# A change to a kernel

A Trainium2 kernel in raw Bass. Each change is traced through the code before it is run; then its result is given, and at the end why.

## The inputs

From the reference program:

~~~python
kernel_name = 'mk_xattn_ffn_d1_seqx_r8_850fe9'
~~~

The reference program's inputs, by name, type and shape:

~~~text
x: float32 [32, 64, 128]
ctx_1024: float32 [32, 64, 128]
mask_BxS2_ff1: float32 [32, 64]
L0_xattn_Wq: float32 [8, 128, 128]
L0_xattn_Wk: float32 [8, 128, 128]
L0_xattn_Wv: float32 [8, 128, 128]
L0_xattn_Wo: float32 [1024, 128]
L0_xattn_W1: float32 [128, 256]
L0_xattn_b1: float32 [256]
L0_xattn_W2: float32 [256, 128]
L0_xattn_b2: float32 [128]
L0_xattn_gamma: float32 [2]
L0_xattn_beta: float32 [2]
L0_ffn_router_w: float32 [16, 128]
L0_ffn_bias: float32 [16]
L0_ffn_gate_w: float32 [16, 128, 128]
L0_ffn_up_w: float32 [16, 128, 128]
L0_ffn_down_w: float32 [16, 128, 128]
L0_ffn_sh_gate_w: float32 [128, 256]
L0_ffn_sh_up_w: float32 [128, 256]
L0_ffn_sh_down_w: float32 [256, 128]
~~~

## The kernel

This version passes the check below. Parts that the changes do not touch are left out, as marked.

~~~python
from contextlib import ExitStack
import concourse.bass as bass
import concourse.mybir as mybir
import numpy as np
F32 = mybir.dt.float32
F32R = mybir.dt.float32r
ALU = mybir.AluOpType
ACT = mybir.ActivationFunctionType
AX = mybir.AxisListType
P = 128
NB, SEQ = 32, 64
T = NB * SEQ
NT = T // P
CH = 4
TPC = NT // CH
CW = T // CH
BPC = NB // CH
NH = 8
HP = NH // 2
NF = 2
NSH = 2
NE = 16
NX = NSH + NE
NG, EPG = 4, 4
TOPK = 4
MARK, TAKEN = 3.0e38, -3.0e38
ROUTE_SCALE = 2.5
BIG = 1.0e30
EPS_IN, EPS_ATTN = 1e-5, 1e-14
SRING = 3
LAG = 4
STEPS = 2 * CH
FEW = 2 * STEPS
def build(nc, x, ctx_in, mask, wq, wk, wv, wo, w1, b1, w2, b2, gamma, beta,
          router_w, bias, gate_w, up_w, down_w, sh_gate, sh_up, sh_down, out):
    es = ExitStack()
    with es:
        es.enter_context(nc.allow_non_contiguous_dma(reason="two small vectors"))
        def sb(name, shape, dt=F32):
            return es.enter_context(nc.sbuf_tensor(name, shape, dt))
        def sem(name):
            return es.enter_context(nc.semaphore(name))
        x_all = sb("x_all", [P, NT, P])
        ctx_all = sb("ctx_all", [P, NT, P])
# ... lines 45 to 54 left out
        wv_in, wo_in = wvo_in[:, 0], wvo_in[:, 1]
        w1_in = sb("w1_in", [P, NF * P])
        w2_in = sb("w2_in", [P, NF, P])
        w_exp = sb("w_exp", [P, NX, 3 * P])
        ident = sb("ident", [P, P])
        neg_half = sb("neg_half", [P, TPC])
        wT = sb("wT", [P, 3, NH, P])
        qk_hi, qk_lo = sb("qk_hi", [P, NH, P], F32R), sb("qk_lo", [P, NH, P], F32R)
        vo_hi, vo_lo = sb("vo_hi", [P, NH * P], F32R), sb("vo_lo", [P, NH * P], F32R)
        ctx_now = sb("ctx_now", [P, TPC, P])
        xnT_hi, xnT_lo = sb("xnT_hi", [P, CW], F32R), sb("xnT_lo", [P, CW], F32R)
        cT_hi, cT_lo = sb("cT_hi", [P, CW], F32R), sb("cT_lo", [P, CW], F32R)
        cT_m = sb("cT_m", [P, CW + SEQ])
        q_T = sb("q_T", [P, BPC, NH, SEQ])
        v_o = [sb(f"v_o{i}", [P, NH, P]) for i in range(2)]
        sc_m = [sb(f"sc_m{i}", [P, 2, HP, SEQ]) for i in range(SRING)]
        prob = [sb(f"prob{i}", [P, HP, 2, SEQ]) for i in range(2)]
        nmax = [sb(f"nmax{i}", [P, 2 * HP]) for i in range(SRING)]
        esum = [sb(f"esum{i}", [P, 2 * HP]) for i in range(SRING)]
# ... lines 74 to 99 left out
        act_hi = [w[:].rearrange("p h k -> p (h k)")[:, i * CW:(i + 1) * CW] for w in (qk_hi, qk_lo) for i in range(2)]
        act_lo = [w[:, i * CW:(i + 1) * CW] for w in (vo_hi, vo_lo) for i in range(2)]
        comb_dram = nc.dram_tensor("comb_dram", [2, P, P], F32, kind="Internal").ap()
        BATCH = [(0, NT // 2), (NT // 2, NT // 2)]
# ... lines 104 to 114 left out
                def take(width):
                    nonlocal at
                    at += n * width
                    return room[:, at - n * width:at].rearrange("p (t e) -> p t e", e=width)
# ... lines 119 to 124 left out
        bank = [es.enter_context(nc.psum_tensor(f"bank{i}", [P, CW], F32)) for i in range(8)]
# ... lines 126 to 130 left out
        ld_x0, ld_x, ld_c0, ld_c = sem("ld_x0"), sem("ld_x"), sem("ld_c0"), sem("ld_c")
# ... lines 132 to 139 left out
        wT_done = [sem(f"wT_done{i}") for i in range(3)]
        fold_done = sem("fold_done")
        fold_hi, fold_lo = sem("fold_hi"), sem("fold_lo")
        stat_ready = [sem(f"stat_ready{i}") for i in range(4)]
        mean_var_ready = [sem(f"mean_var_ready{i}") for i in range(4)]
        var_ready = [sem(f"var_ready{i}") for i in range(4)]
        rstd_step = [sem(f"rstd_step{i}") for i in range(4)]
        rstd_ready = [sem(f"rstd_ready{i}") for i in range(4)]
        norm_ready = [sem(f"norm_ready{i}") for i in range(4)]
        ctx_now_ready, b2_beta_ready, x2_ready = sem("ctx_now_ready"), sem("b2_beta_ready"), sem("x2_ready")
        work_full = [sem(f"work_full{i}") for i in range(3)]
        work_free = [sem(f"work_free{i}") for i in range(3)]
        xnT_hi_ready, xnT_ready = sem("xnT_hi_ready"), sem("xnT_ready")
        cT_hi_ready, cT_lo_ready, cT_m_ready = sem("cT_hi_ready"), sem("cT_lo_ready"), sem("cT_m_ready")
        sc_full, sc_taken, max_ready = sem("sc_full"), sem("sc_taken"), sem("max_ready")
        sub_ready, exp_ready, sum_ready, rsum_ready = sem("sub_ready"), sem("exp_ready"), sem("sum_ready"), sem("rsum_ready")
        prob_ready, t_full, prob_T_ready = sem("prob_ready"), sem("t_full"), sem("prob_T_ready")
        av_full, y_ready = sem("av_full"), sem("y_ready")
        post_full, post_free = sem("post_full"), sem("post_free")
# ... lines 159 to 168 left out
        act_hi_ready, act_lo_ready = sem("act_hi_ready"), sem("act_lo_ready")
        acc_copied = [sem(f"acc_copied{i}") for i in range(CH)]
        out_turned, out_ready, stored = sem("out_turned"), sem("out_ready"), sem("stored")
        fold_bank = [bank[6], bank[7], bank[3], bank[4]]
        USES = 2 + NH + 2 * TPC
        per_slot = USES // 3
        assert USES % 3 == 0
        QUERY, VALUE = 2, 2 + NH
        def nth_use(c, k):
            return c * per_slot + (k // 3 + 1)
        FIRST = [(0, 0), (0, 1), (1, 0), (1, 1), (2, 0), (2, 1), (3, 0), (3, 1),
                 (0, 2), (1, 2), (0, 3), (1, 3), (2, 2), (2, 3), (3, 2), (3, 3)]
        LATER = [(i, c) for i in range(2) for c in range(CH)]
        def early(j):
            return isinstance(j, int) and j == 0
        def weighted(n):
            return not (isinstance(n, int) and n < FEW and FIRST[n][0] < NSH)
        def weighed_count(n):
            return n + 1 - (sum(not weighted(m) for m in range(n + 1)) if isinstance(n, int) else NSH * CH)
        POSTS = 4
        def post_count(c, k):
            return c * POSTS + k
# ... lines 191 to 197 left out
        def _(sp):
            sp.dma_start(x_all[:, 0:TPC, :], x_t[:, 0:TPC, :]).then_inc(ld_x0, 16)
            sp.dma_start(wv_in, wv.rearrange("h d v -> d h v")).then_inc(ld_wv, 16)
            sp.dma_start(ctx_all[:, 0:TPC, :], c_t[:, 0:TPC, :]).then_inc(ld_c0, 16)
            sp.dma_start(wo_in, wo.rearrange("(h v) d -> v h d", v=P)).then_inc(ld_wo, 16)
            sp.dma_start(mask_row[:], mask.rearrange("b s -> (b s)").partition_broadcast(P)).then_inc(ld_mask, 16)
            sp.dma_start(small_in[0:NE, :], router_w).then_inc(ld_small, 16)
            sp.dma_start(small_in[NE:NE + NF, :], b1.rearrange("(j f) -> j f", f=P)).then_inc(ld_small, 16)
            sp.dma_start(x_all[:, TPC:, :], x_t[:, TPC:, :]).then_inc(ld_x, 16)
            sp.dma_start(ctx_all[:, TPC:, :], c_t[:, TPC:, :]).then_inc(ld_c, 16)
            sp.dma_start(gam[:], gamma.partition_broadcast(P)).then_inc(ld_vec, 16)
            sp.dma_start(bet[:], beta.partition_broadcast(P)).then_inc(ld_vec, 16)
            sp.dma_start(b2_row[:], b2.partition_broadcast(P)).then_inc(ld_vec, 16)
            sp.dma_start(bias_row[:], bias.partition_broadcast(P)).then_inc(ld_vec, 16)
            sp.dma_start(w1_in[:], w1).then_inc(ld_ffn, 16)
            sp.dma_start(w2_in[:], w2.rearrange("(j f) d -> f j d", f=P)).then_inc(ld_ffn, 16)
            for i, w in enumerate((sh_gate, sh_up)):
                sp.dma_start(w_exp[:, 0:NSH, i * P:(i + 1) * P], w.rearrange("d (e f) -> d e f", f=P)).then_inc(ld_exp, 16)
            sp.dma_start(w_exp[:, 0:NSH, 2 * P:], sh_down.rearrange("(e f) d -> f e d", f=P)).then_inc(ld_exp, 16)
            sp.dma_start(w_exp[:, NSH:, 0:P], gate_w.rearrange("e d f -> d e f")).then_inc(ld_exp, 16)
            sp.dma_start(w_exp[:, NSH:, P:2 * P], up_w.rearrange("e d f -> d e f")).then_inc(ld_exp, 16)
            sp.dma_start(w_exp[:, NSH:, 2 * P:], down_w.rearrange("e f d -> f e d")).then_inc(ld_exp, 16)
            rows = comb_dram.rearrange("a n p -> (a n) p")
            by_expert = comb_dram.rearrange("a (t e) p -> e (a t) p", e=NE)
            def to_all(e, t0, tn):
                return by_expert[bass.ds(e, 1), t0:t0 + tn].rearrange("e t p -> (e t) p").partition_broadcast(P)
            for b, (t0, tn) in enumerate(BATCH):
                sp.wait_ge(comb_T_ready, b + 1)
                sp.dma_start(rows[t0 * NE:(t0 + tn) * NE], comb_T[0:tn * NE, b, :]).then_inc(comb_stored, 16)
                sp.wait_ge(comb_stored, 16 * (b + 1))
                for i in range(2):
                    sp.dma_start(comb[i][:, t0 * P:(t0 + tn) * P].rearrange("p (t n) -> p t n", n=P),
                                 to_all(i, t0, tn)).then_inc(comb_loaded[i], 16)
            def load_combine(j, i, used):
                sp.wait_ge(weighed_ready, used)
                sp.dma_start(comb[i].rearrange("p (t n) -> p t n", n=P),
                             to_all(j * 2 + (i - NSH), 0, NT)).then_inc(comb_loaded[i], 16)
            for i in range(2):
                load_combine(2, i, weighed_count(FIRST.index((2 + i, CH - 1))))
            with sp.Fori(3, NX // 2) as j:
                load_combine(j, 0, weighed_count(j * STEPS - CH - 1))
                load_combine(j, 1, weighed_count(j * STEPS - 1))
            for c in range(CH):
                sp.wait_ge(out_ready, c + 1)
                sp.dma_start(out_t[:, c * TPC:(c + 1) * TPC, :],
                             x2[:, c * TPC:(c + 1) * TPC, :]).then_inc(stored, 16)
            sp.wait_ge(stored, 16 * CH)
        @block.gpsimd
        def _(pool):
            def inverse_root(n, c):
                pool.wait_ge(var_ready[n], c + 1)
                if n in (1, 2):
                    pool.tensor_tensor(rstd[n][:], var_eps[n][:], neg_half[:], ALU.pow).then_inc(rstd_step[n], 1)
                    pool.wait_ge(rstd_step[n], c + 1)
                    pool.tensor_scalar(rstd_g[n][:], rstd[n][:], gam[:, n - 1:n], None,
                                       ALU.mult).then_inc(rstd_ready[n], 1)
                else:
                    pool.tensor_tensor(rstd[n][:], var_eps[n][:], neg_half[:], ALU.pow).then_inc(rstd_ready[n], 1)
            def subtract_max(c, p):
                i = (c * TPC + p) % SRING
                pool.wait_ge(max_ready, c * TPC + (p + 1))
                pool.tensor_tensor(sc_m[i][:], sc_m[i][:],
                                   nmax[i][:].rearrange("p (b h) -> p b h", h=HP).unsqueeze(3)
                                   .to_broadcast([P, 2, HP, SEQ]), ALU.add).then_inc(sub_ready, 1)
            def normalise_probs(c, p):
                i = (c * TPC + p) % SRING
                pool.wait_ge(rsum_ready, c * TPC + (p + 1))
                if not (c == 0 and p < 2):
                    pool.wait_ge(t_full, c * TPC + (p - 1))
                pool.tensor_tensor(prob[p % 2][:].rearrange("p h b t -> p b h t"), sc_m[i][:],
                                   rsum[i][:].rearrange("p (b h) -> p b h", h=HP).unsqueeze(3)
                                   .to_broadcast([P, 2, HP, SEQ]), ALU.mult).then_inc(prob_ready, 1)
            def add_b2(c):
                pool.wait_ge(norm_ready[1], c + 1)
                if c:
                    pool.wait_ge(norm_ready[2], c)
                pool.tensor_tensor(x1_b2[:], x1[:], b2_beta[:].unsqueeze(1).to_broadcast([P, TPC, P]),
                                   ALU.add).then_inc(x1_b2_ready, 1)
            def add_beta(c):
                pool.wait_ge(norm_ready[0], c + 1)
                now = x_all[:, c * TPC:(c + 1) * TPC, :]
                pool.tensor_scalar(now, now, bet[:, 1:2], None, ALU.add).then_inc(x_beta_ready, 1)
            pool.memset(ident[:], 1.0).then_inc(const_step, 1)
            pool.wait_ge(const_step, 1)
            pool.affine_select(out=ident[:], in_=ident[:], compare_op=ALU.is_equal, fill=0.0, base=0,
# ... lines 283 to 295 left out
            pool.wait_ge(ld_vec, 64)
            pool.tensor_scalar(b2_beta[:], b2_row[:], bet[:, 0:1], None, ALU.add).then_inc(b2_beta_ready, 1)
            pool.wait_ge(b2_beta_ready, 1)
            def split_lo(part, e, slot):
                a, b = (0, 2 * P) if part == "gu" else (2 * P, 3 * P)
                hi, lo = (gu_hi_ready, gu_lo_ready) if part == "gu" else (dn_hi_ready, dn_lo_ready)
                pool.wait_ge(hi, e + 1)
                pool.tensor_tensor(we_lo[slot][:, a:b], w_exp[:, bass.ds(e, 1), a:b].rearrange("p e n -> p (e n)"),
                                   we_hi[slot][:, a:b].bitcast(F32), ALU.subtract).then_inc(lo, 1)
            for c in range(CH + 1):
                now, last, before = c < CH, c >= 1, c >= 2
                if last:
                    normalise_probs(c - 1, 3)
                if before:
                    inverse_root(2, c - 2)
                if last:
                    add_beta(c - 1)
                if before and now:
                    for part in ("gu", "dn"):
                        split_lo(part, c - 2, c - 2)
                if c == CH:
                    for e in (2, 3):
                        for part in ("gu", "dn"):
                            split_lo(part, e, e)
                if before and now:
                    inverse_root(3, c - 2)
                if now:
                    subtract_max(c, 0)
                if last:
                    inverse_root(1, c - 1)
                if not now:
                    break
                subtract_max(c, 1)
# ... lines 329 to 337 left out
            def weigh(j, k):
                n = j * STEPS + k
                i, c = (FIRST if early(j) else LATER)[k]
                pool.wait_ge(s_u_ready, n + 1)
                pool.wait_ge(act_lo_ready, n - 1)
                if early(j):
                    i -= NSH
                    if c in (0, CH // 2):
                        pool.wait_ge(comb_loaded[i], 16 if c == 0 else 32)
                elif c == 0:
                    pool.wait_ge(comb_loaded[i], j * 16 + 16)
                pool.tensor_tensor(act[k % 2], s_u[k % 2], comb[i][:, c * CW:(c + 1) * CW], ALU.mult).then_inc(weighed_ready, 1)
            def experts(j, last):
                for k in range(STEPS):
                    if k == 0:
                        split_lo("gu", j * 2 + 1, 1)
                    if k == 3:
                        split_lo("dn", j * 2, 0)
                    if k == 4 and not last:
                        split_lo("gu", j * 2 + 2, 0)
                    if k == 5:
                        split_lo("dn", j * 2 + 1, 1)
                    weigh(j, k)
            add_b2(CH - 1)
            inverse_root(3, CH - 2)
            for k in range(FEW):
                if weighted(k):
                    weigh(0, k)
                if k == 5:
                    inverse_root(2, CH - 1)
                if k == 6:
                    inverse_root(3, CH - 1)
                if 8 <= k < 12:
                    pool.wait_ge(act_lo_ready, k)
                    pool.wait_ge(act_hi_ready, k + 1)
                    pool.tensor_tensor(act_lo[k % 4], act[k % 2], act_hi[k % 4].bitcast(F32),
                                       ALU.subtract).then_inc(act_lo_ready, 1)
                if k == 13:
                    split_lo("gu", 4, 0)
            with pool.Fori(2, NX // 2 - 1) as j:
                experts(j, False)
            experts(NX // 2 - 1, True)
        @block.scalar
        def _(a):
            a.dma_start(wqk_in[:, 0], wq.rearrange("h d k -> d h k")).then_inc(ld_wq, 16)
            a.dma_start(wqk_in[:, 1], wk.rearrange("h d k -> d h k")).then_inc(ld_wk, 16)
            def copy_ctx(c):
                if c:
                    a.wait_ge(work_full[1], nth_use(c - 1, 1))
                a.copy(ctx_now[:], ctx_all[:, bass.ts(c, TPC), :]).then_inc(ctx_now_ready, 1)
            def xnT_high(c):
                a.wait_ge(work_full[0], nth_use(c, 0))
                if c:
                    a.wait_ge(work_full[(VALUE - 1) % 3], nth_use(c - 1, VALUE - 1))
                a.copy(xnT_hi[:], work[0][:]).then_inc(xnT_hi_ready, 1)
            def cT_high(c):
                a.wait_ge(work_full[1], nth_use(c, 1))
                if c:
                    a.wait_ge(work_full[(USES - 1) % 3], nth_use(c - 1, USES - 1))
                a.copy(cT_hi[:], work[1][:]).then_inc(cT_hi_ready, 1)
            def query(c, h):
                k = QUERY + h
                a.wait_ge(work_full[k % 3], nth_use(c, k))
                if h == 0 and c:
                    a.wait_ge(sc_full, c * TPC)
                a.copy(q_T[:, :, h, :], work[k % 3][:].rearrange("p (b s) -> p b s", s=SEQ)
                       ).then_inc(work_free[k % 3], 1)
            def value(c, p):
                if not (c == 0 and p < 2):
                    a.wait_ge(av_full, c * TPC + (p - 1))
                for j in range(2):
                    k = VALUE + 2 * p + j
                    a.wait_ge(work_full[k % 3], nth_use(c, k))
                    a.copy(v_o[p % 2][:, j * HP:(j + 1) * HP, :].rearrange("p h d -> p (h d)"),
                           work[k % 3][:]).then_inc(work_free[k % 3], 1)
            def exponent(c, p):
                a.wait_ge(sub_ready, c * TPC + (p + 1))
                i = (c * TPC + p) % SRING
                a.activation(sc_m[i][:], sc_m[i][:], ACT.Exp).then_inc(exp_ready, 1)
            def spread(c, p):
                a.wait_ge(t_full, c * TPC + (p + 1))
                if not (c == 0 and p < 2):
                    a.wait_ge(av_full, c * TPC + (p - 1))
                for s in range(2):
                    rows = slice(s * SEQ, (s + 1) * SEQ)
                    last = a.copy(prob_T[p % 2][rows, :, s, :],
                                  t_bank[rows, :].rearrange("p (h s) -> p h s", s=SEQ))
                last.then_inc(prob_T_ready, 1)
            def turn_x1(c):
                a.wait_ge(post_full, c * POSTS + 1)
                a.activation(x1_T[:], post_bank[:], ACT.Identity, bias=bet[:, 0:1]).then_inc(post_free, 1)
            def hidden(c, j):
                a.wait_ge(post_full, c * POSTS + (2 + j))
                a.activation(hid[:, j, :], post_bank[:], ACT.Relu,
                             bias=small_T[:, NE + j:NE + j + 1]).then_inc(post_free, 1)
            def xm_high(c):
                a.wait_ge(xm_full, c + 1)
                if c:
                    a.wait_ge(mT_lo_ready, c)
                    a.wait_ge(logits_full, c)
                a.copy(xm_T[:], xm_bank[c][:]).then_inc(xm_T_ready, 1)
                a.wait_ge(xm_T_ready, c + 1)
                a.copy(mT_hi[:, bass.ts(c, CW)], xm_T[:]).then_inc(mT_hi_ready, 1)
            def fold_high(i):
                a.wait_ge(fold_done, i + 1)
                hi, half = (qk_hi, qk_hi, vo_hi, vo_hi)[i], i % 2
                dst = hi[:, half * HP:(half + 1) * HP, :].rearrange("p h d -> p (h d)") if i < 2 else \
                    hi[:, half * CW:(half + 1) * CW]
                a.copy(dst, fold_bank[i][:]).then_inc(fold_hi, 1)
            def router_sigmoid(b):
                t0, tn = BATCH[b]
                a.wait_ge(logits_ready, (t0 + tn) // TPC)
                if b == 0:
                    a.activation(scratch[b].score, logits[:, t0:t0 + tn, :], ACT.Exp, scale=-1.0).then_inc(sigmoid_ready, 1)
                else:
                    a.activation(scratch[b].score, logits[:, t0:t0 + tn, :], ACT.Sigmoid).then_inc(sigmoid_ready, 1)
            def split_hi(part, e, slot):
                a0, b0 = (0, 2 * P) if part == "gu" else (2 * P, 3 * P)
                hi = gu_hi_ready if part == "gu" else dn_hi_ready
                a.copy(we_hi[slot][:, a0:b0],
                       w_exp[:, bass.ds(e, 1), a0:b0].rearrange("p e n -> p (e n)")).then_inc(hi, 1)
            for i in range(3):
                a.wait_ge(w_turned, 2 * i + 1)
                a.copy(wT[:, i, 0:HP, :].rearrange("p h d -> p (h d)"), bank[2 * i][:]).then_inc(wT_done[i], 1)
                if i == 1:
                    a.wait_ge(ld_c0, 16)
                    copy_ctx(0)
            for i in range(2):
                fold_high(i)
            for c in range(CH + 1):
                now, last, before = c < CH, c >= 1, c >= 2
                if last:
                    spread(c - 1, 2)
                if now:
                    xnT_high(c)
                    cT_high(c)
                if c == 0:
# ... lines 475 to 477 left out
                    a.wait_ge(small_zero, 1)
                    a.copy(small_T[:, 0:NE + NF], t_bank[:, 0:NE + NF]).then_inc(small_done, 1)
                    a.wait_ge(small_done, 1)
                    a.wait_ge(zero_done, 1)
# ... lines 482 to 505 left out
                exponent(c, 2)
                if last:
                    hidden(c - 1, 0)
                value(c, 2)
                if last:
                    hidden(c - 1, 1)
                spread(c, 1)
                exponent(c, 3)
                value(c, 3)
                if c + 1 < CH:
                    if c == 0:
                        a.wait_ge(ld_c, 16)
                    copy_ctx(c + 1)
                if c:
                    if c == 1:
                        a.wait_ge(ld_exp, 6 * 16)
                    for part in ("gu", "dn"):
                        split_hi(part, c - 1, c - 1)
            def gate(j, k):
                n = j * STEPS + k
                a.wait_ge(h_full, n + 1)
                if not (early(j) and k < 2):
                    a.wait_ge(s_u_ready, n - 1)
                a.activation(silu[k % 2], h_bank[k % 2][:], ACT.Silu).then_inc(silu_ready, 1)
            def act_high(j, k):
                n = j * STEPS + k
                if weighted(n):
                    a.wait_ge(weighed_ready, weighed_count(n))
                else:
                    a.wait_ge(s_u_ready, n + 1)
                if not (early(j) and k < 4):
                    a.wait_ge(down_full, n - 3)
                a.copy(act_hi[k % 4], act[k % 2]).then_inc(act_hi_ready, 1)
            def experts(j, last):
                for k in range(STEPS):
# ... lines 541 to 551 left out
                        split_hi("dn", j * 2 + 1, 1)
                    gate(j, k)
                    act_high(j, k - 1)
            for k in range(FEW):
                gate(0, k)
                if k == 2:
                    turn_x1(CH - 1)
                if k == 3:
                    hidden(CH - 1, 0)
                if k == 4:
                    hidden(CH - 1, 1)
                if k == 9:
                    xm_high(CH - 1)
                    router_sigmoid(1)
                if 1 <= k <= 12:
                    act_high(0, k - 1)
                if k == 5:
                    xm_high(CH - 2)
                if k == 14:
                    act_high(0, 12)
                    a.wait_ge(u_full, FIRST.index((0, CH - 1)) + 1)
                    split_hi("gu", 4, 0)
                if k == 15:
                    act_high(0, 13)
# ... lines 576 to 580 left out
            for c in range(0, CH, 2):
                a.wait_ge(down_full, NX * CH - CH + c + 1)
                a.copy(q_flat[:, c * CW:(c + 1) * CW], acc[c][:]).then_inc(acc_copied[c], 1)
        @block.vector
        def _(v):
            def statistics(n, c, src):
                for t in range(TPC):
                    last = v.bn_stats(stat[n][:, t, :], src[:, t, :])
                last.then_inc(stat_ready[n], 1)
                v.wait_ge(stat_ready[n], c + 1)
                for t in range(TPC):
                    last = v.bn_aggr(mean_var[n][:, t, :], stat[n][:, t, :])
                last.then_inc(mean_var_ready[n], 1)
                v.wait_ge(mean_var_ready[n], c + 1)
                v.tensor_scalar(var_eps[n][:], mean_var[n][:, :, 1], EPS_ATTN if n in (1, 2) else EPS_IN, None,
                                ALU.add).then_inc(var_ready[n], 1)
            def normalise(n, c, src):
                v.wait_ge(rstd_ready[n], c + 1)
                by = rstd_g if n in (1, 2) else rstd
                for t in range(TPC):
                    last = v.tensor_scalar(cen[n][:, t, :], src[:, t, :], mean_var[n][:, t, 0:1], by[n][:, t:t + 1],
                                           ALU.subtract, ALU.mult)
                last.then_inc(norm_ready[n], 1)
            def tokens(t, c):
                return t[:, c * TPC:(c + 1) * TPC, :]
            def residual(c):
                normalise(2, c, z)
                v.wait_ge(norm_ready[2], c + 1)
                v.wait_ge(x_beta_ready, c + 1)
                v.tensor_tensor(tokens(x2, c), ffn_n[:], tokens(x_beta, c), ALU.add).then_inc(x2_ready, 1)
                v.wait_ge(x2_ready, c + 1)
            def xnT_low(c):
                v.wait_ge(xnT_hi_ready, c + 1)
                v.tensor_tensor(xnT_lo[:], work[0][:], xnT_hi[:].bitcast(F32), ALU.subtract).then_inc(work_free[0], 1)
# ... lines 615 to 623 left out
            def query(c, h):
                k = QUERY + h
                v.wait_ge(work_full[k % 3], nth_use(c, k))
                v.tensor_copy(q_T[:, :, h, :], work[k % 3][:].rearrange("p (b s) -> p b s", s=SEQ)
                              ).then_inc(work_free[k % 3], 1)
# ... lines 629 to 650 left out
            def add_ctx(c, p):
                v.wait_ge(av_full, c * TPC + (p + 1))
                tile = y[:, bass.ds(c * TPC + p, 1), :].rearrange("p o d -> p (o d)")
                v.tensor_tensor(tile, av_bank[:, 0:P], tile, ALU.add).then_inc(y_ready, 1)
            def add_ffn(c):
                v.wait_ge(post_full, c * POSTS + 4)
                v.wait_ge(x1_b2_ready, c + 1)
                v.tensor_tensor(z[:], post_bank[:].rearrange("p (t d) -> p t d", d=P), x1_b2[:],
                                ALU.add).then_inc(post_free, 1)
                v.wait_ge(post_free, post_count(c, 4))
            def xm_low(c):
                v.wait_ge(mT_hi_ready, c + 1)
                v.tensor_tensor(mT_lo[:, bass.ts(c, CW)], xm_T[:], mT_hi[:, bass.ts(c, CW)].bitcast(F32),
                                ALU.subtract).then_inc(mT_lo_ready, 1)
            def take_logits(c):
                v.wait_ge(logits_full, c + 1)
                v.tensor_copy(logits[:, bass.ts(c, TPC), :],
                              xm_bank[c][:].rearrange("p (t n) -> p t n", n=P)[:, :, 0:NE]).then_inc(logits_ready, 1)
            def fold_low(i):
                v.wait_ge(fold_hi, i + 1)
                half = i % 2
                dst, src = (w[:, half * HP:(half + 1) * HP, :].rearrange("p h d -> p (h d)") if i < 2 else
                            w[:, half * CW:(half + 1) * CW] for w in ((qk_lo, qk_hi) if i < 2 else (vo_lo, vo_hi)))
                v.tensor_tensor(dst, fold_bank[i][:], src.bitcast(F32), ALU.subtract).then_inc(fold_lo, 1)
# ... lines 675 to 687 left out
            def done(ins):
                steps[0] += 1
                ins.then_inc(route_step, 1)
                v.wait_ge(route_step, steps[0])
            def by_token(t, b, n):
                t0, tn = BATCH[b]
                return t[:, t0:t0 + tn].unsqueeze(2).to_broadcast([P, tn, n])
            def bias_scores(b):
                r = scratch[b]
                v.wait_ge(sigmoid_ready, b + 1)
                if b == 0:
                    done(v.tensor_scalar(r.m_tmp, r.score, 1.0, None, ALU.add))
                    done(v.reciprocal(r.score, r.m_tmp))
                v.memset(r.choice[:, :, NE:], MARK)
                done(v.tensor_tensor(r.biased, r.score, bias_row[:].unsqueeze(1).to_broadcast([P, r.n, NE]), ALU.add))
            def group_scores(b):
                r = scratch[b]
                s4 = r.biased.rearrange("p t (g n) -> p t g n", n=EPG)
                v.tensor_tensor(r.pair_sum[:, :, :, 0:3], s4[:, :, :, 0:3], s4[:, :, :, 1:4], ALU.add)
                v.tensor_tensor(r.pair_sum[:, :, :, 3:5], s4[:, :, :, 0:2], s4[:, :, :, 2:4], ALU.add)
                done(v.tensor_tensor(r.pair_sum[:, :, :, 5:6], s4[:, :, :, 0:1], s4[:, :, :, 3:4], ALU.add))
                done(v.tensor_reduce(r.g_score, r.pair_sum, AX.X, ALU.max))
            def keep_groups(b):
                r = scratch[b]
                mine = r.g_score.unsqueeze(3).to_broadcast([P, r.n, NG, NG])
                other = r.g_score.unsqueeze(2).to_broadcast([P, r.n, NG, NG])
                before = lower[:].unsqueeze(1).to_broadcast([P, r.n, NG, NG])
                if b == 0:
                    v.wait_ge(const_step, 4)
                v.tensor_tensor(r.gg_a, other, mine, ALU.is_gt)
                done(v.tensor_tensor(r.gg_b, other, mine, ALU.is_equal))
                done(v.tensor_tensor(r.gg_b, r.gg_b, before, ALU.mult))
                done(v.tensor_tensor(r.gg_a, r.gg_a, r.gg_b, ALU.add))
                done(v.tensor_reduce(r.g_rank, r.gg_a, AX.X, ALU.add))
                drop = r.g_rank.unsqueeze(3).to_broadcast([P, r.n, NG, EPG])
                less = r.g_less.unsqueeze(3).to_broadcast([P, r.n, NG, EPG])
                v.tensor_scalar(r.g_less, r.g_rank, 1.5, -1.0, ALU.is_gt, ALU.mult)
                done(v.scalar_tensor_tensor(r.m_tmp.rearrange("p t (g n) -> p t g n", n=EPG), drop, 1.5,
                                            r.biased.rearrange("p t (g n) -> p t g n", n=EPG), ALU.is_lt, ALU.mult))
                done(v.tensor_tensor(r.choice[:, :, 0:NE].rearrange("p t (g n) -> p t g n", n=EPG),
                                     r.m_tmp.rearrange("p t (g n) -> p t g n", n=EPG), less, ALU.add))
            def keep_experts(b):
                r = scratch[b]
                t0, tn = BATCH[b]
                for t in range(tn):
                    last = v.max(top8[:, t0 + t, :], r.choice[:, t, 0:NE])
                done(last)
                done(v.memset(top8[:, t0:t0 + tn, TOPK:], MARK))
                for t in range(tn):
                    last = v.match_replace(r.taken[:, t, :], top8[:, t0 + t, :], r.choice[:, t, :], TAKEN)
                done(last)
            def combine(b):
                r = scratch[b]
                t0, tn = BATCH[b]
                total = w_sum[:, t0:t0 + tn]
                done(v.scalar_tensor_tensor(r.kept_score, r.taken[:, :, 0:NE], TAKEN, r.score,
                                            ALU.is_equal, ALU.mult))
                done(v.tensor_reduce(total, r.kept_score, AX.X, ALU.add))
                done(v.tensor_scalar(total, total, 1e-20, None, ALU.add))
                done(v.reciprocal(w_inv[:, t0:t0 + tn], total))
                v.scalar_tensor_tensor(comb_w[:, t0:t0 + tn, :], r.kept_score, ROUTE_SCALE, by_token(w_inv, b, NE),
                                       ALU.mult, ALU.mult).then_inc(route_done, 1)
            def take_combine(b):
                rows = BATCH[b][1] * NE
                v.wait_ge(comb_turned, b + 1)
                v.tensor_copy(comb_T[0:rows, b, :], comb_bank[b][0:rows, 0:P]).then_inc(comb_T_ready, 1)
            for c in range(CH + 1):
# ... lines 755 to 799 left out
                if c == 0:
                    v.wait_ge(ld_x, 16)
                    v.wait_ge(ld_c, 16)
                if c + 1 < CH:
                    statistics(0, c + 1, tokens(x_all, c + 1))
# ... lines 805 to 819 left out
            def gate_up(j, k):
# ... lines 821 to 823 left out
                if not weighted(n):
                    if k >= 2:
                        v.wait_ge(act_lo_ready, n - 1)
                    v.tensor_tensor(act[k % 2], u_bank[k % 2][:], silu[k % 2], ALU.mult).then_inc(s_u_ready, 1)
                    return
                if weighted(n - 2):
                    v.wait_ge(weighed_ready, weighed_count(n - 2))
                v.tensor_tensor(s_u[k % 2], u_bank[k % 2][:], silu[k % 2], ALU.mult).then_inc(s_u_ready, 1)
            def act_low(j, k):
                n = j * STEPS + k
                v.wait_ge(act_hi_ready, n + 1)
                v.tensor_tensor(act_lo[k % 4], act[k % 2], act_hi[k % 4].bitcast(F32),
                                ALU.subtract).then_inc(act_lo_ready, 1)
            last = CH - 1
            for k in range(FEW):
                gate_up(0, k)
                if k == 0:
                    take_combine(0)
                    normalise(1, last, tokens(y, last))
                if k == 1:
                    residual(last - 1)
                if k == 2:
                    statistics(3, last - 1, tokens(x2, last - 1))
                if k == 3:
                    act_low(0, 2)
                    normalise(3, last - 1, tokens(x2, last - 1))
                if k == 5:
                    add_ffn(last)
                    statistics(2, last, z)
                    act_low(0, 4)
                    xm_low(last - 1)
                if k == 6:
                    take_logits(last - 1)
                    residual(last)
                    statistics(3, last, tokens(x2, last))
                    act_low(0, 5)
                if k == 8:
                    act_low(0, 7)
                if k == 9:
                    xm_low(last)
                    take_logits(last)
                    bias_scores(1)
                    group_scores(1)
                if k == 10:
                    keep_groups(1)
                if k == 11:
                    keep_experts(1)
                    combine(1)
                    take_combine(1)
                if 1 <= k < 8 and k not in (3, 5, 6):
                    act_low(0, k - 1)
                if k == 7:
                    normalise(3, last, tokens(x2, last))
                if k == 14:
                    v.wait_ge(act_lo_ready, 12)
                    act_low(0, 12)
                if k == 15:
                    act_low(0, 13)
                    act_low(0, 14)
            with v.Fori(2, NX // 2) as j:
                for k in range(STEPS):
                    gate_up(j, k)
                    act_low(j, k - 1)
            act_low(NX // 2, -1)
            for c in range(1, CH, 2):
                v.wait_ge(down_full, NX * CH - CH + c + 1)
                v.tensor_copy(q_flat[:, c * CW:(c + 1) * CW], acc[c][:]).then_inc(acc_copied[c], 1)
            for c in range(CH):
                v.wait_ge(out_turned, c + 1)
                v.tensor_tensor(x2[:, c * TPC:(c + 1) * TPC, :], (h_bank + u_bank)[c][:].rearrange("p (t d) -> p t d", d=P),
                                x2[:, c * TPC:(c + 1) * TPC, :], ALU.add).then_inc(out_ready, 1)
        @block.tensor
        def _(pe):
            def three(dst, w_hi, w_lo, m_hi, m_lo, start, stop):
                pe.matmul(dst, w_hi, m_hi, start=start, stop=False)
                pe.matmul(dst, w_hi, m_lo, start=False, stop=False)
                return pe.matmul(dst, w_lo, m_hi, start=False, stop=stop)
            def work_bank(c, k):
                if not (c == 0 and k < 3):
                    pe.wait_ge(work_free[k % 3], nth_use(c, k) - 1)
                return work[k % 3]
            def turn_xn(c):
                w = work_bank(c, 0)
                pe.wait_ge(norm_ready[0], c + 1)
                for t in range(TPC):
                    last = pe.transpose(w[:, t * P:(t + 1) * P], xn[:, t, :], ident[:])
                last.then_inc(work_full[0], 1)
            def turn_ctx(c):
                w = work_bank(c, 1)
                pe.wait_ge(ctx_now_ready, c + 1)
                for t in range(TPC):
                    last = pe.transpose(w[:, t * P:(t + 1) * P], ctx_now[:, t, :], ident[:])
                last.then_inc(work_full[1], 1)
            def queries(c, heads):
                pe.wait_ge(work_free[0], nth_use(c, 0))
                for h in heads:
                    k = QUERY + h
                    w = work_bank(c, k)
                    three(w[:], qk_hi[:, h, :], qk_lo[:, h, :], xnT_hi[:], xnT_lo[:], True, True
                          ).then_inc(work_full[k % 3], 1)
            def values(c, p):
                if p == 0:
                    pe.wait_ge(cT_lo_ready, c + 1)
                tok = slice(p * P, (p + 1) * P)
                for j in range(2):
                    k = VALUE + 2 * p + j
                    w = work_bank(c, k)
                    cols = slice(j * CW, (j + 1) * CW)
                    three_moving(w[:], cT_hi[:, tok], cT_lo[:, tok], vo_hi[:, cols], vo_lo[:, cols]
                                 ).then_inc(work_full[k % 3], 1)
            def three_moving(dst, w_hi, w_lo, m_hi, m_lo):
                return three(dst, w_hi, w_lo, m_hi, m_lo, True, True)
            def scores(c, p):
                if p == 0:
                    for k in range(VALUE - 3, VALUE):
                        pe.wait_ge(work_free[k % 3], nth_use(c, k))
                    pe.wait_ge(work_free[1], nth_use(c, 1))
                if not (c == 0 and p == 0):
                    pe.wait_ge(sc_taken, c * TPC + p)
# ... lines 943 to 968 left out
            def post_bank_for(c, k):
                pe.wait_ge(post_free, post_count(c, k))
            def turn_x1(c):
                pe.wait_ge(norm_ready[1], c + 1)
                if 0 < c < CH - 1:
                    pe.wait_ge(logits_ready, c)
                if c == CH - 1:
                    post_bank_for(c, 0)
                for t in range(TPC):
                    last = pe.transpose(post_bank[:, t * P:(t + 1) * P], x1[:, t, :], ident[:])
                last.then_inc(post_full, 1)
            def ffn_up(c, j):
                post_bank_for(c, 1 + j)
                pe.matmul(post_bank[:], w1_in[:, j * P:(j + 1) * P], x1_T[:],
                          start=True, stop=True).then_inc(post_full, 1)
            def ffn_down(c):
                post_bank_for(c, 3)
                for t in range(TPC):
                    for j in range(NF):
                        last = pe.matmul(post_bank[:, t * P:(t + 1) * P], hid[:, j, t * P:(t + 1) * P],
                                         w2_in[:, j, :], start=(j == 0), stop=(j == NF - 1))
                last.then_inc(post_full, 1)
            def turn_xm(c):
                if c == CH - 2:
                    pe.wait_ge(work_free[2], nth_use(CH - 1, USES - 1))
                    pe.wait_ge(comb_T_ready, 1)
                else:
                    post_bank_for(c, POSTS)
                pe.wait_ge(norm_ready[3], c + 1)
                for t in range(TPC):
                    last = pe.transpose(xm_bank[c][:, t * P:(t + 1) * P], xm[:, t, :], ident[:])
                last.then_inc(xm_full, 1)
            def route(c):
                pe.wait_ge(xm_T_ready, c + 1)
                for t in range(TPC):
                    last = pe.matmul(xm_bank[c][:, t * P:(t + 1) * P], xm_T[:, t * P:(t + 1) * P], small_T[:],
                                     start=True, stop=True)
                last.then_inc(logits_full, 1)
# ... lines 1007 to 1083 left out
            def turn_combine(b):
                t0, tn = BATCH[b]
                pe.wait_ge(route_done, b + 1)
                if b == 0:
                    pe.wait_ge(work_free[2], nth_use(CH - 1, USES - 1))
                else:
                    pe.wait_ge(logits_ready, CH)
                pe.transpose(comb_bank[b][0:tn * NE, 0:P], comb_w[:, t0:t0 + tn, :].rearrange("p t e -> p (t e)"),
                             ident[:]).then_inc(comb_turned, 1)
            def up(j, k):
                n = j * STEPS + k
# ... lines 1095 to 1106 left out
                three(u_bank[k % 2][:], we_hi[i][:, P:2 * P], we_lo[i][:, P:2 * P], mT_hi[:, cols], mT_lo[:, cols],
                      True, True).then_inc(u_full, 1)
            def down(j, k, stop=False):
                n = j * STEPS + k
                if isinstance(j, int) and n < FEW:
                    i, c = FIRST[n]
                    pe.wait_ge(dn_lo_ready, i + 1)
                else:
                    i, c = LATER[k]
                    if c == 0:
                        pe.wait_ge(dn_lo_ready, j * 2 + (i + 1) - (2 if k < 0 else 0))
                pe.wait_ge(act_lo_ready, n + 1)
                start = isinstance(j, int) and n < FEW and i == 0
                three(acc[c][:], we_hi[i][:, 2 * P:], we_lo[i][:, 2 * P:], act_hi[k % 4], act_lo[k % 4],
                      start, stop).then_inc(down_full, 1)
            for k in range(FEW):
                up(0, k)
                if k == 0:
                    attend(CH - 1, TPC - 1)
                    turn_combine(0)
                    pe.wait_ge(y_ready, NT)
                if k == 2:
                    turn_x1(CH - 1)
                if k == 3:
                    ffn_up(CH - 1, 0)
                if k == 4:
                    ffn_up(CH - 1, 1)
                if k == 5:
                    ffn_down(CH - 1)
                if k == 12:
                    pe.wait_ge(logits_ready, CH - 1)
                if k == 9:
                    turn_xm(CH - 1)
                if LAG <= k < 14 and k != 10:
                    down(0, k - LAG)
                if k == 5:
                    turn_xm(CH - 2)
                if k == 6:
                    route(CH - 2)
                if k == 9:
                    route(CH - 1)
                    down(0, 6)
                if k == 13:
                    turn_combine(1)
                    pe.wait_ge(comb_T_ready, 2)
                    down(0, 10)
                    down(0, 11)
            for k in range(STEPS):
                up(2, k)
                down(2, k - LAG)
            with pe.Fori(3, NX // 2) as j:
# ... lines 1158 to 1169 left out
_INS = ['x', 'ctx_1024', 'mask_BxS2_ff1', 'L0_xattn_Wq', 'L0_xattn_Wk', 'L0_xattn_Wv', 'L0_xattn_Wo', 'L0_xattn_W1',
# ... lines 1171 to 1173 left out
def kernel(**inputs):
# ... lines 1175 to 1178 left out
    for name in _INS:
        a = np.ascontiguousarray(inputs[name])
        arrays[f"in_{name}"] = a
        args.append(nc.dram_tensor(f"in_{name}", a.shape, mybir.dt.from_np(a.dtype), kind="ExternalInput").ap())
    args.append(nc.dram_tensor("out_x", (NB, SEQ, P), F32, kind="ExternalOutput").ap())
# ... lines 1184 to 1187 left out
~~~

## The check

Each version is built for the chip and then run in the instruction-level simulator with its race detector on. The run must end, and the outputs must be finite and agree with the reference within bounds. A version can fail by a data race, a semaphore race, a deadlock, NaN or inf, wrong values, a read of memory that it has not written, or a refusal by the build. The simulator fills memory that was never written with NaN and refuses most reads of bytes that still belong to an earlier tile.

## Change 1, to the kernel above

~~~diff
--- before.py
+++ after.py
@@ -61,7 +61,6 @@
         wT = sb("wT", [P, 3, NH, P])
         qk_hi, qk_lo = sb("qk_hi", [P, NH, P], F32R), sb("qk_lo", [P, NH, P], F32R)
         vo_hi, vo_lo = sb("vo_hi", [P, NH * P], F32R), sb("vo_lo", [P, NH * P], F32R)
-        ctx_now = sb("ctx_now", [P, TPC, P])
         xnT_hi, xnT_lo = sb("xnT_hi", [P, CW], F32R), sb("xnT_lo", [P, CW], F32R)
         cT_hi, cT_lo = sb("cT_hi", [P, CW], F32R), sb("cT_lo", [P, CW], F32R)
         cT_m = sb("cT_m", [P, CW + SEQ])
@@ -146,7 +145,7 @@
         rstd_step = [sem(f"rstd_step{i}") for i in range(4)]
         rstd_ready = [sem(f"rstd_ready{i}") for i in range(4)]
         norm_ready = [sem(f"norm_ready{i}") for i in range(4)]
-        ctx_now_ready, b2_beta_ready, x2_ready = sem("ctx_now_ready"), sem("b2_beta_ready"), sem("x2_ready")
+        b2_beta_ready, x2_ready = sem("b2_beta_ready"), sem("x2_ready")
         work_full = [sem(f"work_full{i}") for i in range(3)]
         work_free = [sem(f"work_free{i}") for i in range(3)]
         xnT_hi_ready, xnT_ready = sem("xnT_hi_ready"), sem("xnT_ready")
@@ -178,6 +177,7 @@
             return c * per_slot + (k // 3 + 1)
         FIRST = [(0, 0), (0, 1), (1, 0), (1, 1), (2, 0), (2, 1), (3, 0), (3, 1),
                  (0, 2), (1, 2), (0, 3), (1, 3), (2, 2), (2, 3), (3, 2), (3, 3)]
+        POOL_LOW = (0, 1, 2, 3, 8, 9, 10, 11)
         LATER = [(i, c) for i in range(2) for c in range(CH)]
         def early(j):
             return isinstance(j, int) and j == 0
@@ -308,15 +308,14 @@
                     normalise_probs(c - 1, 3)
                 if before:
                     inverse_root(2, c - 2)
-                if last:
+                if last and now:
                     add_beta(c - 1)
                 if before and now:
                     for part in ("gu", "dn"):
                         split_lo(part, c - 2, c - 2)
                 if c == CH:
-                    for e in (2, 3):
-                        for part in ("gu", "dn"):
-                            split_lo(part, e, e)
+                    for part in ("gu", "dn"):
+                        split_lo(part, 2, 2)
                 if before and now:
                     inverse_root(3, c - 2)
                 if now:
@@ -358,20 +357,29 @@
                     if k == 5:
                         split_lo("dn", j * 2 + 1, 1)
                     weigh(j, k)
-            add_b2(CH - 1)
-            inverse_root(3, CH - 2)
+            def act_low(k):
+                if k:
+                    pool.wait_ge(act_lo_ready, k)
+                pool.wait_ge(act_hi_ready, k + 1)
+                pool.tensor_tensor(act_lo[k % 4], act[k % 2], act_hi[k % 4].bitcast(F32),
+                                   ALU.subtract).then_inc(act_lo_ready, 1)
+            for part in ("gu", "dn"):
+                split_lo(part, 3, 3)
             for k in range(FEW):
+                if k == 2:
+                    add_b2(CH - 1)
+                if k == 3:
+                    inverse_root(3, CH - 2)
                 if weighted(k):
                     weigh(0, k)
-                if k == 5:
+                if k in POOL_LOW:
+                    act_low(k)
+                if k == 3:
+                    add_beta(CH - 1)
+                if k == 4:
                     inverse_root(2, CH - 1)
                 if k == 6:
                     inverse_root(3, CH - 1)
-                if 8 <= k < 12:
-                    pool.wait_ge(act_lo_ready, k)
-                    pool.wait_ge(act_hi_ready, k + 1)
-                    pool.tensor_tensor(act_lo[k % 4], act[k % 2], act_hi[k % 4].bitcast(F32),
-                                       ALU.subtract).then_inc(act_lo_ready, 1)
                 if k == 13:
                     split_lo("gu", 4, 0)
             with pool.Fori(2, NX // 2 - 1) as j:
@@ -381,10 +389,6 @@
         def _(a):
             a.dma_start(wqk_in[:, 0], wq.rearrange("h d k -> d h k")).then_inc(ld_wq, 16)
             a.dma_start(wqk_in[:, 1], wk.rearrange("h d k -> d h k")).then_inc(ld_wk, 16)
-            def copy_ctx(c):
-                if c:
-                    a.wait_ge(work_full[1], nth_use(c - 1, 1))
-                a.copy(ctx_now[:], ctx_all[:, bass.ts(c, TPC), :]).then_inc(ctx_now_ready, 1)
             def xnT_high(c):
                 a.wait_ge(work_full[0], nth_use(c, 0))
                 if c:
@@ -459,9 +463,6 @@
             for i in range(3):
                 a.wait_ge(w_turned, 2 * i + 1)
                 a.copy(wT[:, i, 0:HP, :].rearrange("p h d -> p (h d)"), bank[2 * i][:]).then_inc(wT_done[i], 1)
-                if i == 1:
-                    a.wait_ge(ld_c0, 16)
-                    copy_ctx(0)
             for i in range(2):
                 fold_high(i)
             for c in range(CH + 1):
@@ -512,10 +513,6 @@
                 spread(c, 1)
                 exponent(c, 3)
                 value(c, 3)
-                if c + 1 < CH:
-                    if c == 0:
-                        a.wait_ge(ld_c, 16)
-                    copy_ctx(c + 1)
                 if c:
                     if c == 1:
                         a.wait_ge(ld_exp, 6 * 16)
@@ -558,12 +555,12 @@
                     turn_x1(CH - 1)
                 if k == 3:
                     hidden(CH - 1, 0)
-                if k == 4:
+                    act_high(0, 2)
                     hidden(CH - 1, 1)
-                if k == 9:
+                if k == 8:
                     xm_high(CH - 1)
                     router_sigmoid(1)
-                if 1 <= k <= 12:
+                if 1 <= k <= 12 and k != 3:
                     act_high(0, k - 1)
                 if k == 5:
                     xm_high(CH - 2)
@@ -831,6 +828,8 @@
                 v.tensor_tensor(s_u[k % 2], u_bank[k % 2][:], silu[k % 2], ALU.mult).then_inc(s_u_ready, 1)
             def act_low(j, k):
                 n = j * STEPS + k
+                if early(j) and k - 1 in POOL_LOW:
+                    v.wait_ge(act_lo_ready, k)
                 v.wait_ge(act_hi_ready, n + 1)
                 v.tensor_tensor(act_lo[k % 4], act[k % 2], act_hi[k % 4].bitcast(F32),
                                 ALU.subtract).then_inc(act_lo_ready, 1)
@@ -845,40 +844,37 @@
                 if k == 2:
                     statistics(3, last - 1, tokens(x2, last - 1))
                 if k == 3:
-                    act_low(0, 2)
                     normalise(3, last - 1, tokens(x2, last - 1))
-                if k == 5:
+                if k == 4:
                     add_ffn(last)
                     statistics(2, last, z)
+                if k == 5:
                     act_low(0, 4)
-                    xm_low(last - 1)
-                if k == 6:
-                    take_logits(last - 1)
                     residual(last)
                     statistics(3, last, tokens(x2, last))
+                if k == 6:
                     act_low(0, 5)
+                    xm_low(last - 1)
+                    take_logits(last - 1)
+                if k == 7:
+                    normalise(3, last, tokens(x2, last))
+                    act_low(0, 6)
                 if k == 8:
+                    take_logits(last)
+                    xm_low(last)
+                if k == 9:
                     act_low(0, 7)
-                if k == 9:
-                    xm_low(last)
-                    take_logits(last)
                     bias_scores(1)
                     group_scores(1)
+                    keep_groups(1)
                 if k == 10:
-                    keep_groups(1)
+                    keep_experts(1)
                 if k == 11:
-                    keep_experts(1)
                     combine(1)
                     take_combine(1)
-                if 1 <= k < 8 and k not in (3, 5, 6):
-                    act_low(0, k - 1)
-                if k == 7:
-                    normalise(3, last, tokens(x2, last))
-                if k == 14:
-                    v.wait_ge(act_lo_ready, 12)
-                    act_low(0, 12)
+                if k >= 14:
+                    act_low(0, k - 2)
                 if k == 15:
-                    act_low(0, 13)
                     act_low(0, 14)
             with v.Fori(2, NX // 2) as j:
                 for k in range(STEPS):
@@ -910,9 +906,12 @@
                 last.then_inc(work_full[0], 1)
             def turn_ctx(c):
                 w = work_bank(c, 1)
-                pe.wait_ge(ctx_now_ready, c + 1)
+                if c == 0:
+                    pe.wait_ge(ld_c0, 16)
+                if c == 1:
+                    pe.wait_ge(ld_c, 16)
                 for t in range(TPC):
-                    last = pe.transpose(w[:, t * P:(t + 1) * P], ctx_now[:, t, :], ident[:])
+                    last = pe.transpose(w[:, t * P:(t + 1) * P], ctx_all[:, c * TPC + t, :], ident[:])
                 last.then_inc(work_full[1], 1)
             def queries(c, heads):
                 pe.wait_ge(work_free[0], nth_use(c, 0))
@@ -1129,23 +1128,21 @@
                     turn_x1(CH - 1)
                 if k == 3:
                     ffn_up(CH - 1, 0)
+                    ffn_up(CH - 1, 1)
                 if k == 4:
-                    ffn_up(CH - 1, 1)
-                if k == 5:
                     ffn_down(CH - 1)
+                if k == 8:
+                    turn_xm(CH - 1)
                 if k == 12:
                     pe.wait_ge(logits_ready, CH - 1)
-                if k == 9:
-                    turn_xm(CH - 1)
-                if LAG <= k < 14 and k != 10:
+                if LAG <= k < 14:
                     down(0, k - LAG)
                 if k == 5:
                     turn_xm(CH - 2)
                 if k == 6:
                     route(CH - 2)
-                if k == 9:
+                if k == 8:
                     route(CH - 1)
-                    down(0, 6)
                 if k == 13:
                     turn_combine(1)
                     pe.wait_ge(comb_T_ready, 2)
~~~

### Trace

**1. The hunks, in order.**
- SBUF tensor `ctx_now` and semaphore `ctx_now_ready` go.
- `POOL_LOW = (0, 1, 2, 3, 8, 9, 10, 11)` is new.
- Pool, main loop: `add_beta` is limited to `last and now`; at c == CH only expert 2 is split.
- Pool, tail: a new `act_low(k)` on `act_lo`, `act`, `act_hi`, `act_lo_ready`; expert 3 is split before the loop; `add_b2(3)` moves to k 2, `inverse_root(3, 2)` to k 3, `add_beta(3)` to k 3, `inverse_root(2, 3)` to k 4.
- Scalar: `copy_ctx` and its waits on `ld_c0`, `ld_c`, `work_full[1]` go; `act_high(0, 2)` sits between the two `hidden` calls at k 3; `xm_high(3)` and `router_sigmoid(1)` move to k 8.
- Vector: `act_low` gains a wait where the previous index is Pool's; the schedule of k 3 to 15 is rearranged.
- Tensor: `turn_ctx` waits `ld_c0`/`ld_c` and reads `ctx_all`; `ffn_up(3, 1)` moves to k 3, `ffn_down(3)` to k 4, `turn_xm(3)` and `route(3)` to k 8, `down(0, 6)` to k 10.

**2. Is `ctx_all` filled before PE reads it?** `turn_ctx(0)` waits `ld_c0` for 16, which covers tiles 0 to 3. `turn_ctx(1)` waits `ld_c` for 16, covering tiles 4 to 15, and c = 2, 3 follow on the same queue. The full 16 means the data has landed, by the DMA page of the Trainium skill. The operand is an fp32 SBUF slice `[P, P]`, as `ctx_now[:, t, :]` was. Any alias of `ctx_all` lies in left-out lines. The removed `work_full[1]` wait protected only `ctx_now`; `cT_high` keeps its own. Closed by the two new waits.

**3. Who produces each `act_lo`, and do the counts form one sequence?** Pool takes 0 to 3 and 8 to 11. Vector takes 4 (k 5), 5 (k 6), 6 (k 7), 7 (k 9), 12 (k 14), 13 and 14 (k 15). Pool item k waits `act_lo_ready` for k. Vector items 4 and 12 have predecessors 3 and 11 in `POOL_LOW`, so they wait for 4 and 12. Handover values are 4, 8 and 12, each index appears once, and increments are chained. No semaphore race shows here.

**4. Steps k = 0 to 3.** `weighted(n)` is false for n = 0 to 3 and 8 to 11, because `FIRST[n][0] < NSH` there. Pool `act_low(0)` needs `act_hi_ready` 1 from scalar k 1, and `act_high(0, 0)` needs `s_u_ready` 1. Vector `gate_up(0, 2)` waits `act_lo_ready` for n − 1 = 1, supplied by Pool k 0. `gate_up(0, 3)` waits for 2, supplied by Pool k 1. Pool k 2 needs `norm_ready[2]` 3, from `residual(2)` at vector k 1. Scalar k 3 runs `hidden(3, 0)` (`post_full` 14), `act_high(0, 2)`, `hidden(3, 1)` (`post_full` 15); PE's two `ffn_up` calls wait `post_free` 13 and 14, from `turn_x1` and `hidden(3, 0)`. No circle.

**5. Steps k = 4 to 7.** `add_ffn(3)` at k 4 needs `post_full` 16, from PE `ffn_down(3)` at k 4, and `x1_b2_ready` 4, from Pool k 2. `residual(3)` at k 5 needs `rstd_ready[2]` 4 (Pool k 4) and `x_beta_ready` 4 (Pool k 3). Pool `weigh(0, 4)` waits `act_lo_ready` 3, already reached. `normalise(3, 3)` at k 7 needs Pool k 6, whose `var_ready[3]` 4 came from vector k 5; its write of `xm` follows `take_logits(2)`, which waited `logits_full` 3 and so PE's read. After vector k 7 the completed low parts are 0 to 6, so `act_lo_ready` is 7.

**6. Step k = 8.** `FIRST[8] = (0, 2)` is unweighted; `gate_up(0, 8)` waits `act_lo_ready` for 7, which is met. Scalar does `gate(0, 8)`, then `xm_high(3)`, fed by PE `turn_xm(3)`. PE `down(0, 4)` needs `act_lo_ready` 5, then `route(3)` runs. Vector `take_logits(3)` and `xm_low(3)` follow. `router_sigmoid(1)` gets `logits_ready` 4, then scalar `act_high(0, 7)` raises `act_hi_ready` to 8. Vector issues no `act_low` in this trip: the new k 8 branch holds only `take_logits(last)` and `xm_low(last)`.

**7. Step k = 9: can `gate_up(0, 9)` start?** `FIRST[9] = (1, 2)`, so i = 1 < NSH and `weighted(9)` is false. The printed branch is `if k >= 2: v.wait_ge(act_lo_ready, n - 1)`, with n = 9 and hence a wait for 8. The count stands at 7. Increment number eight is `act_low(0, 7)`, which vector itself issues under `if k == 9:`, after `gate_up(0, k)` at the top of the same trip. The wait is ahead of its own increment in one in-order queue.

Could another engine raise the count? Pool's next is `act_low(8)`, under `pool.wait_ge(act_lo_ready, k)` with k = 8, so it waits for the same value. PE and scalar never increment this semaphore. In the earlier text `act_low(0, 7)` stood at k 8, before this wait; the move to k 9 is what inverts the order. Vector stops for ever.

**8. Does anything fail earlier, and what lies beyond?** Left-out lines 821 to 823 precede the branch and could only add waits or define n, which `act_low` prints as `j * STEPS + k`. PE stalls at k 11 at the latest, on `down(0, 7)` waiting for 8; scalar and SP follow. Later PE changes are consistent: `down` covers 0 to 9 for k 4 to 13, then 10 and 11. The waits on `logits_ready` 3 at k 12 and 4 in `turn_combine(1)` still stand before items 8 and 10.

**9. Weighing.** The context read, the shared low-part counter and the moved post-bank steps close on printed waits. The wait for 8 in `gate_up(0, 9)` cannot be met on any schedule, because both possible suppliers stand behind that value. The forecast is a hang at vector step 9, with no earlier fault seen in the printed lines.

Verdict before the run: it deadlocks (chance of passing: 3 in 100).

### Result

The version deadlocked.

~~~text
DeadlockException: Deadlock detected!
simulate(): machine quiescent with 23 timeline(s) still parked — deadlock:
  core 0 I-1775: parked on SemWait { wait: SyncWait { sync_type: semaphore, id: 205, ant_name: Some("act_lo_ready"), wait_mode: sem_ge_imm, wait_value: Some(8), wait_reg: None }, receive_overhead_ns: 7 }
  core 0 I-3034: parked on SemWait { wait: SyncWait { sync_type: semaphore, id: 202, ant_name: Some("s_u_ready"), wait_mode: sem_ge_imm, wait_value: Some(10), wait_reg: None }, receive_overhead_ns: 29 }
[cut]
~~~

## Trying a fix

Step 7 found this fault. I-1775, parked on `act_lo_ready` for 8, matches `gate_up(0, 9)` and Pool's item 8; which, the cut message leaves open. I-3034 wants `s_u_ready` 10, the increment `gate_up(0, 9)` withholds. `act_low(0, 7)` must precede it, after `take_logits(last)` has freed scalar.

~~~diff
--- before.py
+++ after.py
@@ -863,6 +863,6 @@
                     take_logits(last)
                     xm_low(last)
+                    act_low(0, 7)
                 if k == 9:
-                    act_low(0, 7)
                     bias_scores(1)
                     group_scores(1)
~~~

At k 8 `act_low(0, 7)` waits `act_hi_ready` 8. Scalar supplies it after `router_sigmoid(1)`, whose `logits_ready` 4 comes from the preceding `take_logits(last)`. The count then reaches 8 before `gate_up(0, 9)`, and Pool supplies 9 to 12. The later waits close in the printed code. The main risk is a race the hang hid, through left-out aliases of `ctx_all` or the router scratch. Chance of passing: 86 in 100.

The patched version passed the check.

The run confirms that `act_low(0, 7)` at `k == 8` lets the schedule finish, without a race over left-out aliases, which the forecast only guessed at; the patched version was not run on a chip. The patch cures the order and keeps every wait. It gives up only the placement of that one item at `k == 9`. `pe.wait_ge(act_lo_ready, n + 1)` in `down(0, 7)` also asks for 8.

## Why change 1 failed

The deciding rule comes from the code: in one engine's program order a wait must not stand before an increment without which its count cannot be reached. In the kernel before the change, `act_low(0, 7)` under `if k == 8:` protected these lines. By the Trainium skill's PSUM page VectorE's queue is strict FIFO, so a chip would hang too (not run).

The trace in hindsight. The trace's forecast was right, and by the real cause. Step 7 decided it and holds. Recounted: low parts 0 to 6 after `k` 7, handover values 4, 8 and 12, `post_full` 14 to 16, and `down(0, 7)` at `k` 11. The result agrees that nothing stopped the run before that point, and the patched version settles for the simulator the context read, the Pool handovers and the moved post-bank steps, though no run tested those hunks alone. Step 8 leaned on left-out lines 821 to 823 of `gate_up` only to say that they could add waits or define `n`. No second fault showed behind the first.

To carry over. When a software-pipelined schedule moves an increment to a later trip, list the count of that semaphore at the top of each trip and compare it with every wait that the same engine issues before the moved increment, here `gate_up(0, 9)` before `act_low(0, 7)`.
